# A change to a kernel

A Trainium2 kernel in raw Bass. Each change is traced through the code before it is run; then its result is given, and at the end why.

## The inputs

The reference program's inputs, by name, type and shape:

~~~text
x: float32 [4, 512, 256]
ctx_1024: float32 [4, 512, 256]
mask_SxS2_bk1: bool [512, 512]
L0_xattn_Wq: float32 [256, 256]
L0_xattn_bq: float32 [256]
L0_xattn_Wk: float32 [256, 256]
L0_xattn_bk: float32 [256]
L0_xattn_Wv: float32 [256, 256]
L0_xattn_bv: float32 [256]
L0_xattn_Wo: float32 [256, 256]
L0_xattn_bo: float32 [256]
L0_ffn_W1: float32 [8, 256, 1024]
L0_ffn_b1: float32 [8, 1024]
L0_ffn_W2: float32 [8, 1024, 256]
L0_ffn_b2: float32 [8, 256]
L0_ffn_Wr: float32 [256, 8]
L0_ffn_br: float32 [8]
L1_xattn_wq_w: float32 [256, 1024]
L1_xattn_wq_b: float32 [1024]
L1_xattn_wk_w: float32 [256, 1024]
L1_xattn_wk_b: float32 [1024]
L1_xattn_wv_w: float32 [256, 1024]
L1_xattn_wv_b: float32 [1024]
L1_xattn_mk: float32 [1, 128, 1024]
L1_xattn_mv: float32 [1, 128, 1024]
L1_xattn_wo_w: float32 [1024, 256]
L1_xattn_wo_b: float32 [256]
L1_ffn_qweights: int32 [6, 256, 256]
L1_ffn_scales: float32 [6, 256, 16]
L1_ffn_biases: float32 [6, 256]
L1_ffn_lora_a: float32 [6, 32, 256]
L1_ffn_lora_b: float32 [6, 256, 32]
L1_ffn_ln_gamma: float32 [3, 256]
L1_ffn_ln_beta: float32 [3, 256]
~~~

## The kernel

This version passes the check below. Parts that the changes do not touch are left out, as marked.

~~~python
from contextlib import ExitStack
import concourse.bass as bass
from concourse import mybir
F32 = mybir.dt.float32
F32R = mybir.dt.float32r
BF16 = mybir.dt.bfloat16
I32 = mybir.dt.int32
U32 = mybir.dt.uint32
U8 = mybir.dt.uint8
ALU = mybir.AluOpType
ACT = mybir.ActivationFunctionType
AX = mybir.AxisListType.X
P = 128
B, S, D = 4, 512, 256
NT = S // P
DC = D // P
N_TILES = B * NT
EPS = 1e-5
H0, DH0 = 16, 16
SLOT = 32
# ... lines 21 to 27 left out
PAIRS = H1 // 2
KT1 = NT + 1
NLIN, LR, GROUP = 6, 32, 16
E, FF = 8, 1024
FC = FF // P
# ... lines 33 to 35 left out
RING = 3
assert TILES % RING == 0
class Count:
    def __init__(self, sem, per, before=0, first=0):
        self.sem, self.per, self.before, self.first = sem, per, before, first
# ... lines 41 to 43 left out
    def wait(self, eng, b, n):
        at = self.at(b, n)
        if not isinstance(at, int) or at > 0:
            eng.wait_ge(self.sem, at)
# ... lines 48 to 53 left out
def attention0(nc, x_all, A, held):
    with ExitStack() as ctx:
        def sb(name, shape, dt=F32):
            return ctx.enter_context(nc.sbuf_tensor("a0_" + name, shape, dt))
        def ps(name, shape, dt=F32):
            return ctx.enter_context(nc.psum_tensor("a0_" + name, shape, dt))
        def sem(name):
            return ctx.enter_context(nc.semaphore("a0_" + name))
        M_BANKS = 3
        wq, wk = sb("wq", [P, DC, D]), sb("wk", [P, DC, D])
        wv = sb("wv", [P, DC, H0 * SLOT])
        wo = sb("wo", [P, NG0, D])
        bv = sb("bv", [P, H0 * SLOT])
# ... lines 67 to 79 left out
        stats = sb("stats", [P, NT, 6])
        mean_var = sb("mean_var", [P, NT, 2])
        rstd = sb("rstd", [P, NT])
        minus_half = sb("minus_half", [P, NT])
# ... lines 84 to 95 left out
        o_norm = sb("o_norm", [P, NG0, S])
# ... lines 97 to 120 left out
        FILLS = {"query": 1, "key": 1, "maximum": 1, "turn": 1, "rows": NT, "sums": 1}
        DVE_FILLS = {"maximum": 1, "rows": NT, "sums": 1}
        def fills(kinds, last_g=NG0 - 1):
            return sum(kinds.get(w, 0) for g in range(last_g + 1) for j in range(PARTS) for w in steps(g, j, True))
        BEFORE = NT + 2 + 2 + N_MAX + 1
        DVE_BEFORE = NT + 2 + N_MAX
        AT_END = 2 + 1 + NT // 2
        assert (fills(FILLS) + AT_END) % M_BANKS == 0
        x_in, weights_in, loaded = sem("x_in"), sem("weights_in"), sem("loaded")
        consts, prep = sem("consts"), sem("prep")
# ... lines 131 to 133 left out
        rstd_ready = Count(sem("rstd_ready"), 1)
        xn_ready = Count(sem("xn_ready"), 1)
        biased = Count(sem("biased"), 1)
        m_full = Count(sem("m_full"), fills(FILLS) + AT_END, BEFORE)
        m_free = Count(sem("m_free"), fills(DVE_FILLS) + AT_END, DVE_BEFORE)
# ... lines 139 to 148 left out
        norm_ready = Count(sem("norm_ready"), NG0)
        block = ctx.enter_context(nc.Block())
        class Fill:
            def __init__(self, start=0):
                self.n = start
            def bank(self):
                self.n += 1
                return p_m[:, (BEFORE + self.n - 1) % M_BANKS, :]
        @block.sync
        def _(sp):
# ... lines 159 to 171 left out
            def stack(b, half):
                at = 8 * (half % 2)
                for n, (stack, parts) in enumerate(halves):
                    split_ready.wait(sp, b, 2 * half + n + 1)
                    for k, part in enumerate(parts):
                        sp.dma_start(stack[DH0 * k:DH0 * (k + 1), at:at + G0, :].bitcast(F32),
                                     part[0:P // 2, n, :].bitcast(F32)).then_inc(stacked[0].sem, 16)
# ... lines 179 to 209 left out
        def _(pool):
# ... lines 211 to 223 left out
            def invert_deviation(b):
                stats_done.wait(pool, b, 3 + 3)
                pool.tensor_tensor(rstd[:], rstd[:], minus_half[:], ALU.pow).then_inc(rstd_ready.sem, 1)
            def bias(b):
                xn_ready.wait(pool, b, 1 + 1)
                xb = x_all[:, bass.ds((b + 1) * NT, NT), :]
# ... lines 230 to 238 left out
        def _(act):
# ... lines 240 to 244 left out
            def project(b, half, n, m):
# ... lines 246 to 249 left out
                for dst in (full, hi):
                    last = act.activation(dst[:, n, :], m, ACT.Identity, bias=bqk[:, n, at:at + 1],
                                          scale=(DH0 ** -0.5, 1.0)[n])
# ... lines 253 to 291 left out
        def _(dve):
            bv_slots = bv[:].rearrange("p (h s) -> p h s", s=SLOT)
            def begin_norm(b):
                xb = x_all[:, bass.ds((b + 1) * NT, NT), :]
                for t in range(NT):
                    last = dve.bn_stats(stats[:, t, :], xb[:, t, :])
                last.then_inc(stats_done.sem, 1)
                stats_done.wait_apart(dve, b, 3 + 1, x_in, 16)
                for t in range(NT):
                    last = dve.bn_aggr(mean_var[:, t, :], stats[:, t, :])
# ... lines 302 to 304 left out
            def end_norm(b):
                xb = x_all[:, bass.ds((b + 1) * NT, NT), :]
                rstd_ready.wait(dve, b, 1 + 1)
                for t in range(NT):
                    last = dve.tensor_scalar(xn[:, t, :], xb[:, t, :], mean_var[:, t, 0:1], rstd[:, t:t + 1],
# ... lines 310 to 348 left out
            def turn(b, ahead):
# ... lines 350 to 377 left out
                xb = x_all[:, bass.ds(b * NT, NT), :]
                biased.wait(dve, b, 1)
                for i in range(NT // 2):
                    m = fill.bank()
                    m_full.wait(dve, b, fill.n)
                    for k in range(2):
                        t = 2 * i + k
                        last = dve.scalar_tensor_tensor(out=xb[:, t, :], in0=m[:, D * k:D * (k + 1)],
# ... lines 386 to 420 left out
        def _(pe):
            class Banks(Fill):
# ... lines 423 to 425 left out
                def free(self, count=m_free, n=None):
                    if len(self.readers) >= M_BANKS:
                        before, at = self.readers[-M_BANKS]
                        before.wait(pe, self.b, at)
                    if n is None:
                        self.freed += 1
                        n = self.freed
                    self.readers.append((count, n))
                    return self.bank()
            def done(mm):
                mm.then_inc(m_full.sem, 1)
# ... lines 437 to 443 left out
            def project(b, banks, half, n):
# ... lines 445 to 450 left out
                w, src = ((wq, xn_t), (wk, ctx_t))[n]
# ... lines 452 to 501 left out
            def turn(b, ahead):
# ... lines 503 to 533 left out
                for i in range(NT // 2):
                    m = banks.free()
                    if i == 0:
                        norm_ready.wait(pe, b, NG0)
# ... lines 538 to 545 left out
            pe.wait_ge(consts, 2)
# ... lines 547 to 550 left out
            pe.wait_ge(loaded, 16 * 5)
# ... lines 552 to 554 left out
                maximum(-1, banks, NG0, i)
            turn_maxima(-1, banks, NG0)
            with pe.Fori(0, B - 1) as b:
                turn(b, True)
            turn(B - 1, False)
# ... lines 560 to 571 stand in the diff
        for dst, src in ((self.bqk[:], A["L1_bqk"]), (self.wq[:], A["L1_wq"]), (self.wk[:], A["L1_wk"]),
                         (self.wv[:], A["L1_wv"]),
# ... lines 574 to 579 stand in the diff
            return ctx.enter_context(nc.sbuf_tensor("a1_" + name, shape, dt))
        def ps(name, shape, dt=F32):
            return ctx.enter_context(nc.psum_tensor("a1_" + name, shape, dt))
        def sem(name):
            return ctx.enter_context(nc.semaphore("a1_" + name))
# ... lines 585 to 587 left out
        HD = H1 * DK
# ... lines 589 to 593 left out
        wq, wk, wv, bv, bo, bqk = held.wq, held.wk, held.wv, held.bv, held.bo, held.bqk
# ... lines 595 to 604 left out
        o_norm = sb("o_norm", [P, PAIRS, S])
# ... lines 606 to 615 left out
        before = small[:, 0:P]
# ... lines 617 to 623 left out
        over, steps_of = (small_2[:, at:at + E * STEPS_OF].rearrange("p (e k) -> p e k", e=E)
                          for at in (5 * N_TILES * E, 5 * N_TILES * E + E * STEPS_OF))
        yb = sb("yb", [P, RING * (TT + 1) * D])
        y = yb[:, 0:RING * TT * D].rearrange("p (r t d) -> p r t d", r=RING, t=TT)
        b2 = yb[:, RING * TT * D:RING * (TT + 1) * D].rearrange("p (r d) -> p r d", r=RING)
        wo = yb[:, 0:PAIRS * D].rearrange("p (a d) -> p a d", d=D)
        slot, gate, owner = sb("slot", [P, N_TILES], U32), sb("gate", [P, N_TILES]), sb("owner", [P, TILES], I32)
        wr = sb("wr", [P, DC, E])
        br = sb("br", [P, E])
# ... lines 633 to 641 stand in the diff
        ends = sb("ends", [P, 2, 2 * E])
        first = sb("first", [P, E])
        slot_f = sb("slot_f", [P, N_TILES])
        owner_f = sb("owner_f", [P, TILES])
        b1 = sb("b1", [P, RING, FC])
        ctx_t = sb("ctx_t", [P, DC, S])
        xn_t = sb("xn_t", [P, DC, S])
        stats = sb("stats", [P, NT, 6])
        mean_var = sb("mean_var", [P, NT, 2])
        rstd = sb("rstd", [P, NT])
# ... lines 652 to 662 left out
        M_BANKS = 3
        p_mo = ps("p_mo", [P, M_BANKS + 1, S])
        p_m, p_o = p_mo[:, 0:M_BANKS, :], p_mo[:, M_BANKS, :]
        p_h = p_s[:].rearrange("p a i n -> p (a i) n")
        p_y = p_mo[:, M_BANKS - 1:M_BANKS + 1, :]
# ... lines 668 to 670 left out
        cleared, e_filled, e_consts, e_loaded = sem("cleared"), sem("e_filled"), sem("e_consts"), sem("e_loaded")
# ... lines 672 to 681 left out
        h_ready = Count(sem("h_ready"), RING * FC)
# ... lines 683 to 692 left out
        ROW_FILLS = 2
        PER_MAX = 2 * (NT + 1)
        def steps(p, kt, ahead, behind):
# ... lines 696 to 708 left out
        FILLS = {"query": 1, "key": 1, "maximum": 1, "turn": 1, "value": 1, "rows": ROW_FILLS, "out": 1, "total": 1}
        DVE_FILLS = {"maximum": 1, "value": 1, "rows": ROW_FILLS, "out": 1, "total": 1}
        def fills(kinds, last_p=PAIRS - 1, last_kt=KT1 - 1):
            return sum(kinds.get(w, 0) for p in range(last_p + 1) for kt in range(KT1)
                       if p < last_p or kt <= last_kt for w in steps(p, kt, True, True))
        BEFORE = ROW_FILLS + 2 * BRING + 2 + RANK * (PER_MAX + 1)
        DVE_BEFORE = ROW_FILLS + 2 + RANK * PER_MAX
        PER = fills(FILLS)
        FIRST = NT + 1
        BASE, DVE_BASE = BEFORE - FIRST, DVE_BEFORE - FIRST
        assert PER % M_BANKS == 0
        loaded, filled_s, prep = sem("loaded"), sem("filled"), sem("prep")
# ... lines 721 to 724 left out
        rstd_ready = Count(sem("rstd_ready"), 1, first=1)
        xn_ready = Count(sem("xn_ready"), 1, first=1)
        biased = Count(sem("biased"), 1, first=1)
        m_full = Count(sem("m_full"), PER, BASE, first=1)
        m_free = Count(sem("m_free"), fills(DVE_FILLS), DVE_BASE, first=1)
# ... lines 730 to 738 left out
        pv_done = Count(sem("pv_done"), KT1 * PAIRS, first=1)
        tile_added = Count(sem("tile_added"), NT * PAIRS, first=1)
        o_read = Count(sem("o_read"), PAIRS, first=1)
        norm_ready = Count(sem("norm_ready"), PAIRS, first=1)
        OPENING = (("key", 0), ("values", 0), ("key", 1), ("values", 1), ("key", 2), ("rows", 0), ("query", 0), ("query", 1),
# ... lines 744 to 749 stand in the diff
                self.n = start
            def bank(self):
                self.n += 1
                return p_m[:, (BASE + self.n - 1) % M_BANKS, :]
        def key_halves(stack, of):
            return (of(stack[0:DK], 0), of(stack[DK:P], 1), of(stack[DK:P], 0), of(stack[0:DK], 1))
        @block.sync
        def _(sp):
            sp.dma_start(wr[:], A["L0_wr"]).then_inc(e_loaded, 16)
            sp.dma_start(br[:], A["L0_br"].partition_broadcast(P)).then_inc(e_loaded, 16)
            for dst, src in ((xn_t[:].rearrange("p c n -> p (c n)"), A["L1_mk"]), (mem_v[:], A["L1_mv"])):
                sp.dma_start(dst, src).then_inc(loaded, 16)
# ... lines 762 to 764 left out
            for i in range(ZERO_PARTS):
                sp.dma_start(A["x_slots"][i * part:(i + 1) * part, :].rearrange("(p r) d -> p (r d)", p=P),
                             zeros[:]).then_inc(cleared, 16)
# ... lines 768 to 783 left out
            sp.wait_ge(scattered, 16 * N_TILES)
# ... lines 785 to 788 left out
            for dst, part in zip(key_halves(mem_hl, lambda half, i: half[:, i].rearrange("p a n -> p (a n)")),
                                 (hi[0:P:2], hi[1:P:2], lo[0:P:2], lo[1:P:2])):
                sp.dma_start(dst.bitcast(F32), part.rearrange("p a n -> p (a n)").bitcast(F32)).then_inc(mem_in, 16)
# ... lines 792 to 802 left out
            def stack_key(p, n, landed):
                s = 2 * (p % HELD)
                for dst, part in zip(key_halves(k_hl, lambda half, i: half[:, s + i, :]),
                                     (hi[0:P:2], hi[1:P:2], lo[0:P:2], lo[1:P:2])):
                    sp.dma_start(dst.bitcast(F32), part[:, n, :].bitcast(F32)).then_inc(landed, 16)
                sp.dma_start(k_h1[0:DK, s:s + 2, :].bitcast(F32), hi[:, n, :].bitcast(F32)).then_inc(landed, 16)
            def stack(b, p):
                split_ready.wait(sp, b, 2 * p + 1)
                stack_query(p, 0, stacked.sem)
                split_ready.wait(sp, b, 2 * p + 2)
                stack_key(p, 1, stacked.sem)
# ... lines 814 to 818 left out
            def turn(b, ahead):
                for p in range(PAIRS):
                    if ahead or p + BRING < PAIRS:
                        stack(b, p + BRING)
                    if p == PAIRS - BRING - 1 and ahead:
                        m_full.wait(sp, b, fills(FILLS, p, 2))
# ... lines 825 to 830 stand in the diff
                stack_key(p, 1, k_first)
            for p in range(BRING):
                split_ready.wait(sp, -1, 2 * PAIRS + BRING + p + 1)
                stack_query(p, p % 2, q_first[p])
                if p:
                    bring_maxima(-1, PAIRS + p - 1)
            sp.wait_ge(y_stored.sem, 16 * TILES)
            sp.dma_start(wo, A["L1_wo"]).then_inc(wo_in, 16)
# ... lines 839 to 843 left out
        def _(pool):
# ... lines 845 to 857 left out
            def invert_deviation_of(u):
                pool.wait_ge(e_stats_done, 3 * u + 3)
                r = e_rstd[:, NT * u:NT * (u + 1)]
                pool.tensor_tensor(r, r, minus_half[:], ALU.pow).then_inc(e_rstd_ready, 1)
# ... lines 862 to 869 left out
            pool.wait_ge(cleared, 16 * ZERO_PARTS)
# ... lines 871 to 874 left out
            pool.wait_ge(scattered, 16 * N_TILES)
# ... lines 876 to 881 left out
            def invert_deviation(b):
                stats_done.wait(pool, b, 3 + 3)
                pool.tensor_tensor(rstd[:], rstd[:], minus_half[:], ALU.pow).then_inc(rstd_ready.sem, 1)
            def bias(b):
                xn_ready.wait(pool, b, 1 + 1)
                xb = x_all[:, bass.ds((b + 1) * NT, NT), :]
                pool.tensor_tensor(xb, xb, bo[:].unsqueeze(1).broadcast_to([P, NT, D]), ALU.add)\
                    .then_inc(biased.sem, 1)
            def add_tile(b, p, kt):
                if kt > 1:
                    tile_added.wait(pool, b, NT * p + kt - 1)
                pv_done.wait(pool, b, KT1 * p + kt + 1)
                pool.tensor_tensor(probs[:, kt], probs[:, kt - 1], probs[:, kt], ALU.add)\
                    .then_inc(tile_added.sem, 1)
            def turn(b, ahead):
# ... lines 897 to 902 stand in the diff
                        bias(b)
            pool.wait_ge(held.loaded, held.LOADS)
            pool.wait_ge(y_stored.sem, 16 * TILES)
            for t in range(N_TILES):
                if t == 2 * NT:
                    invert_deviation(-1)
                pool.indirect_dma_start(out=back[:, t, :], out_offset=None, in_=A["y_slots"],
                                        in_offset=bass.IndirectOffsetOnAxis(ap=slot[:, t:t + 1], axis=0))\
# ... lines 911 to 917 left out
        def _(act):
            for u in range(B):
# ... lines 920 to 922 left out
                for c in range(DC):
                    last = act.activation(e_xn_t[:, u % 2, c, :], p_h[:, 2 * (u % 2) + c, :], ACT.Copy)
                last.then_inc(copied, 1)
            act.wait_ge(shifted_ready, 1)
            act.activation(e_exps[:], shifted[:], ACT.Exp).then_inc(exps_ready, 1)
            with act.Fori(0, TURNS) as i:
                for r in range(RING):
                    for c in range(FC):
# ... lines 931 to 936 left out
                        act.activation(hidden[:, c % 4, :], p_h[:, c % 4, 0:CT], ACT.Gelu, bias=b1[:, r, c:c + 1])\
                           .then_inc(h_ready.sem, 1)
# ... lines 939 to 948 left out
            def exps(b, p, kt, total):
# ... lines 950 to 952 left out
                elif total:
                    m_full.wait(act, b, total)
                act.activation(probs[:, kt, :, :], p_s[:, (KT1 * p + kt) % 2, :, :], ACT.Exp).then_inc(exp_done.sem, 1)
            def read_output(b, p):
                pv_done.wait(act, b, KT1 * (p + 1))
                norm_ready.wait(act, b, p - 1)
                act.activation(o_raw[:, p % 2, :], p_o[:], ACT.Copy).then_inc(o_read.sem, 1)
            def turn(b, ahead, behind):
                fill = Fill(0 if behind else FIRST)
                for p in range(PAIRS):
                    total = None
                    for kt in range(KT1):
                        heads = 0
                        for what in steps(p, kt, ahead, behind):
                            if what in ("query", "key"):
                                m = fill.bank()
                                m_full.wait(act, b, fill.n)
# ... lines 970 to 1006 left out
        def _(dve):
            def measure(u):
                for t in range(NT * u, NT * (u + 1)):
                    last = dve.bn_stats(e_stats[:, t, :], x_all[:, t, :])
                last.then_inc(e_stats_done, 1)
                dve.wait_ge(e_stats_done, 3 * u + 1)
                for t in range(NT * u, NT * (u + 1)):
                    last = dve.bn_aggr(e_mean_var[:, t, :], e_stats[:, t, :])
                last.then_inc(e_stats_done, 1)
                dve.wait_ge(e_stats_done, 3 * u + 2)
                dve.tensor_scalar(e_rstd[:, NT * u:NT * (u + 1)], e_mean_var[:, NT * u:NT * (u + 1), 1], EPS, None,
                                  ALU.add).then_inc(e_stats_done, 1)
            def scale_rows(u):
                dve.wait_ge(e_rstd_ready, u + 1)
                for t in range(NT * u, NT * (u + 1)):
                    last = dve.tensor_scalar(xn_all[:, t, :], x_all[:, t, :], e_mean_var[:, t, 0:1], e_rstd[:, t:t + 1],
                                             ALU.subtract, ALU.mult)
                last.then_inc(e_xn_ready, 1)
# ... lines 1025 to 1081 left out
            with dve.Fori(0, TURNS) as i:
                for r in range(RING):
# ... lines 1084 to 1088 left out
                    dve.tensor_tensor(y[:, r, :, :], p_y[:, :, 0:D], b2[:, r, :].unsqueeze(1).broadcast_to([P, TT, D]),
                                      ALU.add).then_inc(y_ready.sem, 1)
            def combine(u):
                dve.wait_ge(gathered[u], 16 * NT)
                for t in range(NT * u, NT * (u + 1)):
                    dve.scalar_tensor_tensor(out=x_all[:, t, :], in0=back[:, t, :], scalar=gate[:, t:t + 1],
                                             in1=x_all[:, t, :], op0=ALU.mult, op1=ALU.add).then_inc(combined, 1)
            def begin_norm(b):
                xb = x_all[:, bass.ds((b + 1) * NT, NT), :]
                for t in range(NT):
                    last = dve.bn_stats(stats[:, t, :], xb[:, t, :])
                last.then_inc(stats_done.sem, 1)
                stats_done.wait_apart(dve, b, 3 + 1, prep, 3)
                for t in range(NT):
                    last = dve.bn_aggr(mean_var[:, t, :], stats[:, t, :])
                last.then_inc(stats_done.sem, 1)
                stats_done.wait(dve, b, 3 + 2)
                dve.tensor_scalar(rstd[:], mean_var[:, :, 1], EPS, None, ALU.add).then_inc(stats_done.sem, 1)
            def end_norm(b):
                xb = x_all[:, bass.ds((b + 1) * NT, NT), :]
                rstd_ready.wait(dve, b, 1 + 1)
                for t in range(NT):
                    last = dve.tensor_scalar(xn[:, t, :], xb[:, t, :], mean_var[:, t, 0:1], rstd[:, t:t + 1],
                                             ALU.subtract, ALU.mult)
                last.then_inc(xn_ready.sem, 1)
            def turned_rows(b, fill):
                width = S // ROW_FILLS
                for i in range(ROW_FILLS):
                    m = fill.bank()
                    m_full.wait(dve, b, fill.n)
                    dve.tensor_copy(xn_t[:, :, width * i:width * (i + 1)],
                                    m.rearrange("p (c n) -> p c n", c=DC)).then_inc(m_free.sem, 1)
            def values(b, fill, group, half):
                m = fill.bank()
                m_full.wait(dve, b, fill.n)
                cols = bv[:, 2 * P * (group % 4):2 * P * (group % 4 + 1)]
                dve.tensor_tensor(v[:, group % 2, 2 * half:2 * half + 2, :], m.rearrange("p (t d) -> p t d", t=2),
                                  cols.unsqueeze(1).broadcast_to([P, 2, 2 * P]), ALU.add).then_inc(m_free.sem, 1)
# ... lines 1127 to 1137 left out
            def maximum(b, fill, i):
                m = fill.bank()
                m_full.wait(dve, b, fill.n)
                head, t = i % 2, i // 2
                if t < NT:
                    dve.tensor_reduce(max_ctx[:, NT * head + t:NT * head + t + 1], m, AX, ALU.max)\
                       .then_inc(m_free.sem, 1)
                else:
                    dve.tensor_reduce(max_mem[:, NT * head:NT * (head + 1)],
                                      m.rearrange("p (t n) -> p t n", n=MEM), AX, ALU.max)\
                       .then_inc(m_free.sem, 1)
            def join_maxima(b, done):
                m_free.wait(dve, b, done)
                dve.tensor_tensor(mx[:], max_ctx[:], max_mem[:], ALU.max).then_inc(mx_ready.sem, 1)
            def turn_maxima(b, fill, p):
                m = fill.bank()
                m_full.wait(dve, b, fill.n)
# ... lines 1155 to 1157 left out
            def normalize(b, p, m, n, freed):
                norm_ready.wait(dve, b, p)
                m_full.wait(dve, b, n)
                dve.reciprocal(recip[:], m).then_inc(m_free.sem, 1)
                m_free.wait(dve, b, freed)
                o_read.wait(dve, b, p + 1)
                dve.tensor_tensor(o_norm[:, p % PAIRS, :], o_raw[:, p % 2, :], recip[:], ALU.mult).then_inc(norm_ready.sem, 1)
            def add_output(b, fill, t, back):
                m = fill.bank()
                if t == 0:
                    biased.wait(dve, b, 1 - back)
# ... lines 1169 to 1174 stand in the diff
                for p in range(PAIRS):
                    i = half = 0
                    for kt in range(KT1):
                        for what in steps(p, kt, ahead, behind):
                            freed += DVE_FILLS.get(what, 0)
                            if what == "times_v" and kt == 4 and (p or behind):
                                normalize(b, p - 1, *total)
                            elif what == "total":
                                m = fill.bank()
# ... lines 1184 to 1196 left out
                            elif what == "rows":
                                turned_rows(b, fill)
                            elif what in ("query", "key"):
                                split(b, p + BRING, ("query", "key").index(what), fill.bank())
                    if ahead and p == PAIRS - 6:
# ... lines 1202 to 1212 stand in the diff
                m = fill.bank()
                hi_ready.wait(dve, -1, 2 * PAIRS + order + 1)
                dve.scalar_tensor_tensor(out=lo[:, at, :], in0=m, scalar=bqk[:, n, p:p + 1],
                                         in1=hi[:, at, :].bitcast(F32), op0=ALU.add, op1=ALU.subtract)\
                   .then_inc(split_ready.sem, 1)
            dve.wait_ge(mem_in, 16 * KEY_PARTS)
            fill = Fill(PER - BASE)
            for what, p in OPENING:
# ... lines 1221 to 1230 left out
                elif what == "query":
# ... lines 1232 to 1235 left out
                    elif p == 1:
                        combine(2)
                        combine(3)
                        dve.wait_ge(combined, N_TILES)
# ... lines 1240 to 1249 left out
        def _(pe):
# ... lines 1251 to 1306 left out
            class Banks(Fill):
# ... lines 1308 to 1310 left out
                def free(self, count=m_free, n=None):
                    if len(self.readers) >= M_BANKS:
                        before, at = self.readers[-M_BANKS]
                        before.wait(pe, self.b, at)
                    if n is None:
                        self.freed += 1
                        n = self.freed
                    self.readers.append((count, n))
                    return self.bank()
            def done(mm):
                mm.then_inc(m_full.sem, 1)
            def turn_rows(b, banks):
                xn_ready.wait(pe, b, 1 + 1)
                each = NT // ROW_FILLS
# ... lines 1325 to 1331 left out
            def project(b, banks, p, n):
# ... lines 1333 to 1338 left out
                w, src = ((wq, xn_t), (wk, ctx_t))[n]
# ... lines 1340 to 1352 left out
            def maximum(b, banks, p, i, first=None):
                head, t = i % 2, i // 2
                s = 2 * (p % HELD) + head
                rows = slice(DK * head, DK * (head + 1))
# ... lines 1357 to 1405 left out
            def total(b, banks, p):
# ... lines 1407 to 1410 left out
                done(mm)
            def project_out(b, banks, t):
                m = banks.free()
                if t == 0:
                    norm_ready.wait(pe, b, 0)
                for p in range(PAIRS):
# ... lines 1417 to 1422 stand in the diff
                    banks = Banks(b, readers=((m_free, -1), (m_free, 0), (nm_ready, RANK)))
                else:
                    banks = Banks(b, FIRST, FIRST, ((m_free, FIRST - 1), (m_free, FIRST), (nm_ready, RANK)))
                for p in range(PAIRS):
                    i = half = 0
                    first = None
                    for kt in range(KT1):
                        head = 0
                        for what in steps(p, kt, ahead, behind):
# ... lines 1432 to 1448 left out
                            elif what == "total":
                                total(b, banks, p - 1)
                            elif what == "out":
                                project_out(b, banks, kt - 1)
                            elif what == "rows":
# ... lines 1454 to 1462 stand in the diff
                w, src = ((wq, xn_t), (wk, ctx_t))[n]
                for c in range(DC):
                    mm = pe.matmul(m, w[:, c, P * p:P * (p + 1)], src[:, c, :], start=(c == 0), stop=(c == DC - 1))
                done(mm)
            pe.wait_ge(held.loaded, held.LOADS)
# ... lines 1468 to 1471 left out
            for what, p in OPENING:
# ... lines 1473 to 1478 left out
                elif what == "query":
                    if p == 0:
                        m_free.wait(pe, -1, banks.freed)
# ... lines 1482 to 1492 left out
def feed_forward1(nc, x_all, A, held):
    with ExitStack() as ctx:
        def sb(name, shape, dt=F32):
            return ctx.enter_context(nc.sbuf_tensor("f1_" + name, shape, dt))
        def ps(name, shape, dt=F32):
            return ctx.enter_context(nc.psum_tensor("f1_" + name, shape, dt))
# ... lines 1499 to 1508 stand in the diff
        minus_half = sb("minus_half", [P, NT])
        h = sb("h", [P, B, NT, D])
# ... lines 1511 to 1540 stand in the diff
                sp.dma_start(A["out"][u].rearrange("(t p) d -> p t d", p=P),
                             x_all[:, u * NT:(u + 1) * NT, :]).then_inc(stored, 16)
            sp.wait_ge(stored, 16 * B)
        @block.gpsimd
        def _(pool):
            pool.memset(ident[:], 0.0)
            pool.memset(minus_half[:], -0.5).then_inc(cleared, 1)
            pool.wait_ge(cleared, 1)
            pool.affine_select(out=ident[:], in_=ident[:], compare_op=ALU.not_equal, fill=1.0, base=0,
                               pattern=[[-1, P]], channel_multiplier=1).then_inc(consts, 1)
            def invert_deviation(blk, u):
                pool.wait_ge(stats_done, 3 * norms_before(blk, u) + 3)
                pool.tensor_tensor(rstd[:, u, :], rstd[:, u, :], minus_half[:], ALU.pow).then_inc(rstd_ready, 1)
            def add_bias(blk, u):
# ... lines 1555 to 1562 stand in the diff
                    add_bias(blk, u)
                    if u:
                        invert_deviation(blk, u - 1)
                invert_deviation(blk, B - 1)
            for u in range(B):
                pool.wait_ge(biased, B * (BLOCKS - 1) + u + 1)
                xu = x_all[:, u * NT:(u + 1) * NT, :]
                pool.tensor_tensor(xu, xu, h[:, u], ALU.add).then_inc(joined, 1)
        @block.scalar
        def _(act):
            act.wait_ge(loaded, LOADS)
            for k, (blk, second, u) in enumerate(STEPS):
                act.wait_ge(t_full, k + 1)
                for c in range(DC):
                    if second:
                        last = act.activation(y_t[:, u, c, :], p_t[:, k % 2, c, :], ACT.Gelu,
                                              bias=beta[:, blk, c:c + 1], scale=gamma[:, blk, c:c + 1])
                    else:
                        last = act.activation(h_t[:, u, c, :], p_t[:, k % 2, c, :], ACT.Copy)
                last.then_inc(t_read, 1)
        @block.vector
        def _(dve):
            def measure(blk, u, src):
                n = 3 * norms_before(blk, u)
                for t in range(NT):
                    last = dve.bn_stats(stats[:, u, t, :], src[:, t, :])
                last.then_inc(stats_done, 1)
                dve.wait_ge(stats_done, n + 1)
                for t in range(NT):
                    last = dve.bn_aggr(mean_var[:, u, t, :], stats[:, u, t, :])
                last.then_inc(stats_done, 1)
# ... lines 1594 to 1623 stand in the diff
                    dve.tensor_tensor(y[:, u], p_y[:, k % 2], bias[:, 2 * blk, :].unsqueeze(1).broadcast_to([P, NT, D]),
                                      ALU.add).then_inc(lin_read, 1)
                    dve.wait_ge(lin_read, k + 1)
                    measure(blk, u, y[:, u])
                    scale_rows(blk, u, y[:, u], y[:, u], y_ready)
                    continue
                if blk < BLOCKS - 1:
                    dve.wait_ge(biased, B * blk + u + 1)
                    into = h[:, u]
                else:
                    dve.wait_ge(joined, u + 1)
                    into = x_of(u)
                dve.wait_ge(lin_full, k + 1)
                dve.tensor_tensor(into, p_y[:, k % 2], into, ALU.add).then_inc(lin_read, 1)
# ... lines 1638 to 1651 stand in the diff
                if second:
                    pe.wait_ge(y_ready, B * blk + u + 1)
                elif blk == 0:
                    pe.wait_ge(h_ready, u + 1)
                else:
# ... lines 1657 to 1659 left out
                for t in range(NT):
                    for c in range(DC):
                        mm = pe.transpose(p_t[:, k % 2, c, P * t:P * (t + 1)], src[:, u, t, P * c:P * (c + 1)], ident[:])
                mm.then_inc(t_full, 1)
            def linear(k):
# ... lines 1665 to 1672 stand in the diff
                    for c in range(DC):
                        mm = pe.matmul(p_y[:, k % 2, t, :], src_t[:, u, c, P * t:P * (t + 1)], w[:, lin, c, :],
                                       start=(c == 0), stop=(c == DC - 1))
                mm.then_inc(lin_full, 1)
            turn(0)
            for k in range(len(STEPS)):
                if k + 1 < len(STEPS):
                    turn(k + 1)
                linear(k)
def build(nc, A, stages):
    with ExitStack() as ctx:
# ... lines 1684 to 1692 stand in the diff
    def rows(w):
        return np.ascontiguousarray(w.reshape(-1, P, w.shape[-1]).transpose(1, 0, 2))
    out = {"x": a["x"]}
    out["ctx_t"] = np.ascontiguousarray(a["ctx_1024"].reshape(B, S, DC, P).transpose(0, 3, 2, 1))
    mask = a["mask_SxS2_bk1"]
    out["mask"] = np.ascontiguousarray(np.stack([rows(mask), rows(np.ascontiguousarray(mask.T))], axis=1))
    turned = lambda w: w.reshape(-1, 4, 4, DH0).transpose(0, 1, 3, 2).reshape(-1, D)
    out["L0_wq"] = rows(turned(a["L0_xattn_Wq"].T))
    out["L0_wk"] = rows(turned(a["L0_xattn_Wk"].T))
    wv = np.zeros((D, H0, SLOT), np.float32)
    wv[:, :, :DH0] = a["L0_xattn_Wv"].T.reshape(D, H0, DH0)
    out["L0_wv"] = rows(wv.reshape(D, H0 * SLOT))
    bv = np.zeros((H0, SLOT), np.float32)
# ... lines 1706 to 1708 left out
    wo = np.zeros((H0, SLOT, D), np.float32)
# ... lines 1710 to 1726 left out
    out["L1_bqk"] = np.ascontiguousarray(
        np.stack([paired(a["L1_xattn_wq_b"]).reshape(PAIRS, P),
                  paired(a["L1_xattn_wk_b"]).reshape(PAIRS, P)]).transpose(2, 0, 1))
    out["L1_mk"] = np.ascontiguousarray(
        paired(a["L1_xattn_mk"][0]).reshape(MEM, PAIRS, P).transpose(2, 1, 0)).reshape(P, PAIRS * MEM)
    out["L1_mv"] = a["L1_xattn_mv"].reshape(MEM, H1 * DK)
    out["f1_q"] = np.ascontiguousarray(
# ... lines 1734 to 1741 stand in the diff
    return out
STAGES = (attention0, mixture_attention1, feed_forward1)
def program(nc, arrays):
    A = {k: nc.dram_tensor("in_" + k, v.shape, U8 if v.dtype == bool else mybir.dt.from_np(v.dtype),
                              kind="ExternalInput").ap()
# ... lines 1747 to 1749 left out
        A[name] = nc.dram_tensor(name, [TILES * CT, D], F32, kind="Internal").ap()
# ... lines 1751 to 1759 left out
~~~

## The check

Each version is built for the chip and then run in the instruction-level simulator with its race detector on. The run must end, and the outputs must be finite and agree with the reference within bounds. A version can fail by a data race, a semaphore race, a deadlock, NaN or inf, wrong values, a read of memory that it has not written, or a refusal by the build. The simulator fills memory that was never written with NaN and refuses most reads of bytes that still belong to an earlier tile.

## Change 1, to the kernel above

~~~diff
--- before.py
+++ after.py
@@ -560,12 +560,25 @@
 class Attention1Weights:
     HD = H1 * DK
     LOADS = 16 * 6
+    FFN_LOADS = 16 * 3
     def __init__(self, nc, ctx):
         def sb(name, shape):
             return ctx.enter_context(nc.sbuf_tensor("a1_" + name, shape, F32))
-        self.wq, self.wk, self.wv = (sb(name, [P, DC, self.HD]) for name in ("wq", "wk", "wv"))
+        each, lins = DC * self.HD, NLIN * DC * D
+        space = sb("space", [P, 3 * each])
+        assert 3 * each == 2 * lins
+        self.wq, self.wk, self.wv = (space[:, each * i:each * (i + 1)].rearrange("p (c n) -> p c n", c=DC)
+                                     for i in range(3))
+        steps, scale = (space[:, lins * i:lins * (i + 1)].rearrange("p (l c d) -> p l c d", l=NLIN, c=DC)
+                        for i in range(2))
+        self.quant, self.steps, self.scale = steps.bitcast(I32), steps, scale
         self.bv = sb("bv", [P, self.HD])
+        self.lora = self.bv[0:LR * NLIN // 2, :].rearrange("p (k l d) -> p k l d", k=2, l=2)
         self.bo = sb("bo", [P, D])
+        self.stats = sb("row_stats", [P, N_TILES, 6])
+        self.mean_var = sb("row_mean_var", [P, N_TILES, 2])
+        self.rstd = sb("row_rstd", [P, N_TILES])
+        self.ffn_in = ctx.enter_context(nc.semaphore("a1_ffn_in"))
         self.bqk = sb("bqk", [P, 2, PAIRS])
         self.loaded = ctx.enter_context(nc.semaphore("a1_weights_in"))
     def load(self, sp, A):
@@ -574,6 +587,9 @@
                          (self.bv[:], A["L1_bv"].partition_broadcast(P)),
                          (self.bo[:], A["L1_bo"].partition_broadcast(P))):
             sp.dma_start(dst, src).then_inc(self.loaded, 16)
+    def load_feed_forward(self, sp, A):
+        for dst, src in ((self.quant, A["f1_q"]), (self.scale, A["f1_scale"]), (self.bv[0:LR * NLIN // 2, :], A["f1_lora"])):
+            sp.dma_start(dst, src).then_inc(self.ffn_in, 16)
 def mixture_attention1(nc, x_all, A, held):
     with ExitStack() as ctx:
         def sb(name, shape, dt=F32):
@@ -633,9 +649,7 @@
         ident = sb("ident", [P, P])
         ones = sb("ones", [P, P])
         minus_half = sb("minus_half", [P, NT])
-        e_stats = sb("e_stats", [P, N_TILES, 6])
-        e_mean_var = sb("e_mean_var", [P, N_TILES, 2])
-        e_rstd = sb("e_rstd", [P, N_TILES])
+        e_stats, e_mean_var, e_rstd = held.stats, held.mean_var, held.rstd
         top = sb("top", [P, N_TILES])
         e_total = sb("e_total", [P, N_TILES])
         chosen = sb("chosen", [P, N_TILES])
@@ -744,6 +758,7 @@
                    ("maxima", 0), ("query", 2), ("maxima", 1))
         OPENING_FILLS = {"values": 1, "rows": ROW_FILLS, "maxima": PER_MAX + 1}
         bqk_ready, wo_in = sem("bqk_ready"), sem("wo_in")
+        last_out, f_stats_done, f_scaled, f_ready = sem("last_out"), sem("f_stats_done"), sem("f_scaled"), sem("f_ready")
         block = ctx.enter_context(nc.Block())
         class Fill:
             def __init__(self, start=0):
@@ -825,6 +840,10 @@
                         sp.dma_start(ctx_t[:], A["ctx_t"][b + 1]).then_inc(ctx_in.sem, 16)
                     if ahead or p + RANK < PAIRS:
                         bring_maxima(b, p + RANK)
+                    if not ahead and p == PAIRS - 4:
+                        m_full.wait(sp, b, fills(FILLS, p, 2))
+                        m_free.wait(sp, b, fills(DVE_FILLS, p, 2))
+                        held.load_feed_forward(sp, A)
             sp.wait_ge(filled_s, 2)
             for p in range(BRING):
                 split_ready.wait(sp, -1, 2 * PAIRS + p + 1)
@@ -897,6 +916,10 @@
                 for p in range(PAIRS):
                     if ahead and p == PAIRS - 5:
                         invert_deviation(b)
+                    if not ahead and p == PAIRS - 1:
+                        pool.wait_ge(f_stats_done, 3)
+                        r = e_rstd[:, 0:N_TILES - NT].rearrange("p (u t) -> p u t", t=NT)
+                        pool.tensor_tensor(r, r, minus_half[:].unsqueeze(1).broadcast_to([P, B - 1, NT]), ALU.pow)
                     for kt in range(1, KT1):
                         add_tile(b, p, kt)
                     if ahead and p == PAIRS - 2:
@@ -1169,6 +1192,39 @@
                 m_full.wait(dve, b, fill.n)
                 xb = x_all[:, bass.ds((b - back) * NT, NT), :]
                 dve.tensor_tensor(xb[:, t, :], xb[:, t, :], m[:, 0:D], ALU.add).then_inc(m_free.sem, 1)
+            def measure_ahead(b):
+                m_free.wait(dve, b, fills(DVE_FILLS, 1))
+                for t in range(N_TILES - NT):
+                    last = dve.bn_stats(e_stats[:, t, :], x_all[:, t, :])
+                last.then_inc(f_stats_done, 1)
+                dve.wait_ge(f_stats_done, 1)
+                for t in range(N_TILES - NT):
+                    last = dve.bn_aggr(e_mean_var[:, t, :], e_stats[:, t, :])
+                last.then_inc(f_stats_done, 1)
+                dve.wait_ge(f_stats_done, 2)
+                dve.tensor_scalar(e_rstd[:, 0:N_TILES - NT], e_mean_var[:, 0:N_TILES - NT, 1], EPS, None,
+                                  ALU.add).then_inc(f_stats_done, 1)
+            def dequantize():
+                dve.wait_ge(held.ffn_in, held.FFN_LOADS)
+                for lin in range(NLIN):
+                    dve.tensor_scalar(held.steps[:, lin], held.quant[:, lin], 1.0 / 7.5, -1.0, ALU.mult, ALU.add)\
+                       .then_inc(f_scaled, 1)
+                for lin in range(NLIN):
+                    dve.wait_ge(f_scaled, lin + 1)
+                    dve.tensor_tensor(held.scale[:, lin], held.steps[:, lin], held.scale[:, lin], ALU.mult)\
+                       .then_inc(f_ready, 1)
+            def add_lora(b, fill, lin):
+                m = fill.bank()
+                m_full.wait(dve, b, fill.n)
+                dve.wait_ge(f_ready, lin + 1)
+                w = held.scale[:, lin]
+                dve.tensor_tensor(w, w, m.rearrange("p (c d) -> p c d", c=DC), ALU.add).then_inc(m_free.sem, 1)
+            def add_last_output(b, t):
+                if t == 0:
+                    biased.wait(dve, b, 1)
+                dve.wait_ge(last_out, t + 1)
+                xb = x_all[:, NT * b + t, :]
+                dve.tensor_tensor(xb, xb, p_h[:, t, 0:D], ALU.add)
             def turn(b, ahead, behind):
                 fill = Fill(0 if behind else FIRST)
                 freed = 0 if behind else FIRST
@@ -1202,11 +1258,17 @@
                         begin_norm(b)
                     if ahead and p == PAIRS - 5:
                         end_norm(b)
+                    if not ahead and p == PAIRS - 3:
+                        measure_ahead(b)
+                    if not ahead and p == PAIRS - 2:
+                        dequantize()
                 if not ahead:
                     m = fill.bank()
                     normalize(b, PAIRS - 1, m, fill.n, freed + 1)
+                    for lin in range(NLIN):
+                        add_lora(b, fill, lin)
                     for t in range(NT):
-                        add_output(b, fill, t, 0)
+                        add_last_output(b, t)
             def open_split(n, p, at, order, freed):
                 if freed:
                     dve.wait_ge(*freed)
@@ -1417,6 +1479,21 @@
                     mm = pe.matmul(m[:, 0:D], o_norm[:, p, P * t:P * (t + 1)], wo[:, p, :],
                                    start=(p == 0), stop=(p == PAIRS - 1))
                 done(mm)
+            def lora(banks, lin):
+                m = banks.free()
+                rows = slice(LR * (lin // 2), LR * (lin // 2 + 1))
+                for c in range(DC):
+                    mm = pe.matmul(m[:, D * c:D * (c + 1)], held.lora[rows, 0, lin % 2, P * c:P * (c + 1)],
+                                   held.lora[rows, 1, lin % 2, :], start=True, stop=True)
+                done(mm)
+            def project_last(b, t, pairs):
+                for p in pairs:
+                    if t == 0 and p == PAIRS - 2 or p == PAIRS - 1:
+                        norm_ready.wait(pe, b, p + 1)
+                    mm = pe.matmul(p_h[:, t, 0:D], o_norm[:, p, P * t:P * (t + 1)], wo[:, p, :],
+                                   start=(p == 0), stop=(p == PAIRS - 1))
+                if PAIRS - 1 in pairs:
+                    mm.then_inc(last_out, 1)
             def turn(b, ahead, behind):
                 nm_ready.wait(pe, b, RANK)
                 if behind:
@@ -1454,9 +1531,18 @@
                                 turn_rows(b, banks)
                 if not ahead:
                     times_v(b, PAIRS - 1, KT1 - 1)
+                    for t in range(2):
+                        project_last(b, t, range(PAIRS - 1))
                     total(b, banks, PAIRS - 1)
+                    pe.wait_ge(held.ffn_in, held.FFN_LOADS)
+                    for lin in range(2):
+                        lora(banks, lin)
+                    for t in range(2, NT):
+                        project_last(b, t, range(PAIRS - 1))
+                    for lin in range(2, NLIN):
+                        lora(banks, lin)
                     for t in range(NT):
-                        project_out(b + 1, banks, t)
+                        project_last(b, t, (PAIRS - 1,))
                 assert not ahead or (banks.n == m_full.per and banks.freed == m_free.per)
             def open_project(n, p, order):
                 m = banks.free(split_ready, 2 * PAIRS + order + 1)
@@ -1499,10 +1585,7 @@
         def sem(name):
             return ctx.enter_context(nc.semaphore("f1_" + name))
         BLOCKS = NLIN // 2
-        quant = sb("quant", [P, NLIN, DC, D], I32)
-        scale = sb("scale", [P, NLIN, DC, D])
-        lora_a, lora_b = sb("lora_a", [LR, NLIN, D]), sb("lora_b", [LR, NLIN, D])
-        w = sb("w", [P, NLIN, DC, D])
+        w = held.scale
         bias = sb("bias", [P, NLIN, D])
         gamma, beta = sb("gamma", [P, BLOCKS, DC]), sb("beta", [P, BLOCKS, DC])
         ident = sb("ident", [P, P])
@@ -1511,30 +1594,24 @@
         h_t = sb("h_t", [P, B, DC, S])
         y = sb("y", [P, B, NT, D])
         y_t = sb("y_t", [P, B, DC, S])
-        stats = sb("stats", [P, B, NT, 6])
-        mean_var = sb("mean_var", [P, B, NT, 2])
-        rstd = sb("rstd", [P, B, NT])
+        stats, mean_var = (t[:].rearrange("p (u t) k -> p u t k", u=B) for t in (held.stats, held.mean_var))
+        rstd = held.rstd[:].rearrange("p (u t) -> p u t", u=B)
         p_t = ps("p_t", [P, 2, DC, S])
         p_y = ps("p_y", [P, 2, NT, D])
         STEPS = [(blk, second, u) for blk in range(BLOCKS) for second in range(2) for u in range(B)]
-        FIRST_LOADS, LOADS = 16 * 4, 16 * 5
-        cleared, consts, first_in, loaded = sem("cleared"), sem("consts"), sem("first_in"), sem("loaded")
-        dequant, lora_full, w_ready = sem("dequant"), sem("lora_full"), sem("w_ready")
+        LOADS = 16 * 3
+        cleared, consts, loaded = sem("cleared"), sem("consts"), sem("loaded")
         stats_done, rstd_ready = sem("stats_done"), sem("rstd_ready")
         h_ready, y_ready = sem("h_ready"), sem("y_ready")
         t_full, t_read, lin_full, lin_read = sem("t_full"), sem("t_read"), sem("lin_full"), sem("lin_read")
         biased, joined, stored = sem("biased"), sem("joined"), sem("stored")
         block = ctx.enter_context(nc.Block())
         def norms_before(blk, u):
-            return B * (blk + 1) + u
+            return B * (blk + 1) + u - (B - 1)
         @block.sync
         def _(sp):
-            for dst, src in ((lora_a[:], A["f1_la"]), (lora_b[:], A["f1_lb"]), (quant[:, 0], A["f1_q"][:, 0]),
-                             (scale[:, 0], A["f1_scale"][:, 0])):
-                sp.dma_start(dst, src).then_inc(first_in, 16)
             sp.dma_start(bias[:].rearrange("p l d -> p (l d)"), A["f1_bias"].partition_broadcast(P)).then_inc(loaded, 16)
-            for dst, src in ((gamma[:], A["f1_gamma"]), (beta[:], A["f1_beta"]), (quant[:, 1:], A["f1_q"][:, 1:]),
-                             (scale[:, 1:], A["f1_scale"][:, 1:])):
+            for dst, src in ((gamma[:], A["f1_gamma"]), (beta[:], A["f1_beta"])):
                 sp.dma_start(dst, src).then_inc(loaded, 16)
             for u in range(B):
                 sp.wait_ge(lin_read, len(STEPS) - B + u + 1)
@@ -1555,8 +1632,7 @@
                 pool.wait_ge(t_full, 2 * B * blk + u + 1)
                 pool.tensor_tensor(h[:, u], h[:, u], bias[:, 2 * blk + 1, :].unsqueeze(1).broadcast_to([P, NT, D]),
                                    ALU.add).then_inc(biased, 1)
-            for u in range(B):
-                invert_deviation(-1, u)
+            invert_deviation(-1, B - 1)
             pool.wait_ge(loaded, LOADS)
             for blk in range(BLOCKS):
                 for u in range(B):
@@ -1594,30 +1670,19 @@
                 dve.wait_ge(stats_done, n + 2)
                 dve.tensor_scalar(rstd[:, u, :], mean_var[:, u, :, 1], EPS, None, ALU.add).then_inc(stats_done, 1)
             def scale_rows(blk, u, src, dst, ready):
-                dve.wait_ge(rstd_ready, norms_before(blk, u) + 1)
+                if norms_before(blk, u) >= 0:
+                    dve.wait_ge(rstd_ready, norms_before(blk, u) + 1)
                 for t in range(NT):
                     last = dve.tensor_scalar(dst[:, t, :], src[:, t, :], mean_var[:, u, t, 0:1],
                                              rstd[:, u, t:t + 1], ALU.subtract, ALU.mult)
                 last.then_inc(ready, 1)
             def x_of(u):
                 return x_all[:, u * NT:(u + 1) * NT, :]
-            def dequantize(lin):
-                dve.tensor_scalar(w[:, lin], quant[:, lin], 1.0 / 7.5, -1.0, ALU.mult, ALU.add).then_inc(dequant, 1)
-                dve.wait_ge(dequant, 2 * lin + 1)
-                dve.tensor_tensor(w[:, lin], w[:, lin], scale[:, lin], ALU.mult).then_inc(dequant, 1)
-                dve.wait_ge(dequant, 2 * lin + 2)
-                dve.wait_ge(lora_full, lin + 1)
-                dve.tensor_tensor(w[:, lin], w[:, lin], p_y[:, lin % 2, 0:DC, :], ALU.add).then_inc(w_ready, 1)
             for u in range(B):
-                measure(-1, u, x_of(u))
-                if u:
-                    scale_rows(-1, u - 1, x_of(u - 1), h[:, u - 1], h_ready)
-            scale_rows(-1, B - 1, x_of(B - 1), h[:, B - 1], h_ready)
-            dve.wait_ge(first_in, FIRST_LOADS)
-            dequantize(0)
+                if u == 2:
+                    measure(-1, B - 1, x_of(B - 1))
+                scale_rows(-1, u, x_of(u), h[:, u], h_ready)
             dve.wait_ge(loaded, LOADS)
-            for lin in range(1, NLIN):
-                dequantize(lin)
             for k, (blk, second, u) in enumerate(STEPS):
                 if not second:
                     dve.wait_ge(lin_full, k + 1)
@@ -1638,14 +1703,6 @@
         @block.tensor
         def _(pe):
             pe.wait_ge(consts, 1)
-            pe.wait_ge(first_in, FIRST_LOADS)
-            for lin in range(NLIN):
-                if lin >= 2:
-                    pe.wait_ge(w_ready, lin - 1)
-                for c in range(DC):
-                    mm = pe.matmul(p_y[:, lin % 2, c, :], lora_a[:, lin, P * c:P * (c + 1)], lora_b[:, lin, :],
-                                   start=True, stop=True)
-                mm.then_inc(lora_full, 1)
             def turn(k):
                 blk, second, u = STEPS[k]
                 src = (h, y)[second]
@@ -1665,8 +1722,6 @@
                 blk, second, u = STEPS[k]
                 lin, src_t = 2 * blk + second, (h_t, y_t)[second]
                 pe.wait_ge(t_read, k + 1)
-                if k == 0:
-                    pe.wait_ge(w_ready, NLIN)
                 if k >= 2:
                     pe.wait_ge(lin_read, k - 1)
                 for t in range(NT):
@@ -1684,9 +1739,8 @@
         x_all = ctx.enter_context(nc.sbuf_tensor("x_all", [P, N_TILES, D], F32))
         with ExitStack() as held_ctx:
             held = Attention1Weights(nc, held_ctx)
-            for stage in stages[:-1]:
+            for stage in stages:
                 stage(nc, x_all, A, held)
-        stages[-1](nc, x_all, A, None)
 def lay_out(inputs):
     import numpy as np
     a = {k: np.asarray(v) for k, v in inputs.items()}
@@ -1734,8 +1788,9 @@
         a["L1_ffn_qweights"].reshape(NLIN, D, DC, P).transpose(3, 0, 2, 1))
     out["f1_scale"] = np.ascontiguousarray(
         np.repeat(a["L1_ffn_scales"], GROUP, axis=2).reshape(NLIN, D, DC, P).transpose(3, 0, 2, 1))
-    out["f1_la"] = np.ascontiguousarray(a["L1_ffn_lora_a"].transpose(1, 0, 2))
-    out["f1_lb"] = np.ascontiguousarray(a["L1_ffn_lora_b"].transpose(2, 0, 1))
+    lora = np.stack([a["L1_ffn_lora_a"].transpose(1, 0, 2), a["L1_ffn_lora_b"].transpose(2, 0, 1)], axis=1)
+    out["f1_lora"] = np.ascontiguousarray(
+        lora.reshape(LR, 2, NLIN // 2, 2, D).transpose(2, 0, 1, 3, 4)).reshape(NLIN // 2 * LR, 4 * D)
     out["f1_bias"] = a["L1_ffn_biases"].reshape(-1)
     for k in ("gamma", "beta"):
         out["f1_" + k] = np.ascontiguousarray(a["L1_ffn_ln_" + k].reshape(NLIN // 2, DC, P).transpose(2, 0, 1))
~~~

### Trace

1. The hunks, in order.
 - `Attention1Weights`: one `space` tensor carries wq, wk, wv and, over the same bytes, `quant`/`steps` and `scale`. `lora` lies over `bv[0:96]`. Row statistics and `ffn_in` are added.
 - `load_feed_forward`: three DMAs, `ffn_in` to 48.
 - `e_stats`, `e_mean_var`, `e_rstd` become the held tensors.
 - Semaphores `last_out`, `f_stats_done`, `f_scaled`, `f_ready` are added.
 - SP issues the early load at `p == PAIRS - 4`; Pool runs an early pow at `p == PAIRS - 1`.
 - DVE: `measure_ahead`, `dequantize`, `add_lora`, `add_last_output`, and their places in `turn`.
 - PE: `lora`, `project_last` into `p_h`, and the tail of `turn`.
 - feed_forward1: own weights, LoRA and dequantize removed; `norms_before` shifted by B-1; LOADS 48.
 - `build` keeps held for all stages; `lay_out` packs `f1_lora`.

2. Sizes. lins = 6·2·256 = 3072 and 3·each = 6144, so each = 2048, HD = 1024. bv slices of 2P for `group % 4` also give 1024 columns. P = 128 per pair gives PAIRS = 8. wq is columns 0..2047, wk 2048..4095, wv 4096..6143; steps is 0..3071, scale 3072..6143. `bv[0:96]` with k=2, l=2 leaves d=256. The LoRA array goes [r,k,g,l,d] to [g,r,k,l,d], so lin = 2g + l sits on rows 32g, as `rows` and `lin % 2` read it.

3. Does the load overwrite weights still in use? OPENING brings queries and keys 0, 1, 2, so BRING = 3, and maxima 0, 1, so RANK = 2. The last projection, pair 7, is at p = 4. SP waits for `fills(FILLS, 4, 2)`. The same count guards the overwrite of `ctx_t` in an ahead turn, where pair 7's key must have been read; `stack` takes query before key, so the query is covered too. Values presumably read `ctx_t` as well, though the step list is left out. The `m_free` wait covers DVE reads of bv. Steps through p = 4 that serve the current batch are all present in the last turn. If a "rows" fill fell inside that count, the wait would only move to a later fill of p = 4 or 5, which does not depend on `ffn_in`. No cycle is seen.

4. Statistics. `measure_ahead` runs after p = 5 and reads tiles 0..11. Batch 2's output is added by `add_output` early in the turn, on the same engine, and `m_free.wait(dve, b, fills(DVE_FILLS, 1))` covers those adds if the "out" steps lie in p <= 1. `f_stats_done` goes 1, 2, 3; Pool waits for 3. The operand [P,12] viewed as [P,3,4] matches `minus_half` broadcast. The pow has no increment; its reader is in the next block, as is the reader of `add_last_output`. Whether a Block's end drains the engines is not printed. Nothing in this block reads either.

5. Counts in feed_forward1. `norms_before(-1, 3)` = 0, so `measure` waits 1, 2, Pool waits 3, and `scale_rows` waits for `rstd_ready` 1. `norms_before(0, 0)` = 1, waits at 4, 5, 6. For u = 0..2 the value is negative and no wait is made, since the pow was in the earlier block. LOADS counts bias, gamma and beta: 48. The removed `w_ready` waits go with weights finished in the earlier block.

6. Dequantize. `ffn_in` 48 is the full count of three DMAs. `steps[:, lin]` is written over `quant[:, lin]` element for element, with identical addresses, so the shifted overlap hazard of the 2-port mode (the Trainium skill, VectorE page) does not arise. `f_scaled` lin+1 guards the product, `f_ready` lin+1 guards the add. Closed.

7. LoRA banks. PE order in m banks: total(7), lora 0..5. DVE takes total(7) with `fill.bank()`, then six `add_lora`. Equal. Each lora puts two 256-column products in one bank, both with start=True and nothing accumulated later, so a cleared bit costs nothing. Operand rows start at partition 0, 32 or 64, legal row groups. Different row tiles writing one bank would need care, but three banks rotate and `free` waits for the reader three back.

8. `project_last` banks. `p_h` is four banks, t = 0..3. times_v(7, 4) needs the last exp, index 39; ACT finishes index 38 before it, so both halves of `p_s` are read. The partial sum over p = 0..6 stays in bank t and pair 7 adds to it; no other start=True touches those banks. DVE reads bank t only after `last_out` t+1. Closed.

9. `project_last` reads of `o_norm`. At t = 0 the matmuls of p = 0..5 have no wait; only p = 6 has `norm_ready.wait(pe, b, 7)`. Who orders `o_norm[0..5]` before them? The output chain: `read_output(b, 6)` waits `norm_ready.wait(act, b, 5)`, which means pairs 0..4 are normalized, and the reuse of `p_o` by pair 7 needs o_read 7. Pairs 0..4 are therefore covered. Is pair 5?

10. Pair 5 is normalized by DVE at p = 6, kt = 4. Its `norm_ready` increment brings the count to 6. Searching for something PE meets after that:
 - In p = 6 and 7 of the last turn there are no projections (p+3 > 7) and no maxima (p+2 > 7), so the m fills are total(5), total(6), then total(7) after the first two `project_last` calls.
 - total(6) waits for the reader three back, a fill of p = 5. Even lora 0 waits only on total(5)'s reciprocal, which increments before the multiply into `o_norm`.
 - Pool's `f_stats_done` 3 comes from `measure_ahead`, after p = 5, before pair 5's normalize.
 - ACT's wait for count 6 is in `read_output(b, 7)`, after times_v(7, 4), and is not a condition of PE's first tail matmuls.
 So the matmul t = 0, p = 5 reads `o_norm[:, 5]` with no printed edge from the DVE write. In the old code `project_out(b + 1, ...)` waited for all of `norm_ready` before its first matmul. The bodies of `times_v` and the score steps are left out; a wait there could close this.

11. Deadlock at the tail: PE waits norm_ready 7, which needs total(6) and o_read 7, both earlier. DVE's dequantize waits only for DMAs and for its own `f_scaled`. normalize(7) needs total(7) and times_v(7, 4). lora 3 needs add_lora(0), which follows normalize(7). No cycle.

12. Weighing. Weight overwrite, counts, layout, banks and the statistics shift all close or lean on modest inferences. One access stays open: PE's read of pair 5 of `o_norm` before the `norm_ready` wait placed one matmul too late. By time the write is likely earlier, but by semaphores nothing printed orders it, and a race detector goes by order. The forecast is a data race, with real weight on a pass if a left-out wait covers pair 5.

Verdict before the run: it fails with a data race (chance of passing: 48 in 100).

### Result

The version failed with a data race.

~~~text
RaceCondition: Single-core race (core 0)
READ(a1_o_norm) without proper synchronization with prior op WRITE(a1_o_norm) which is DVE instruction #1443, but this READ is only synchronized with DVE instructions through #1416.
Prior Instruction I-6474 : DVE TensorTensor wait:S[a1_o_read]>=30 out=[dt.float32@a1_o_norm_set+2560:[[4096, 128], [1, 512]]] in=[dt.float32@a1_o_raw_set+512:[[1024, 128], [1, 512]], dt.float32@a1_recip_set:[[512, 128], [1, 512]]] op=AluOpType.mult  update:S[a1_norm_ready]++1
Current Instruction I-9457 :  PE Matmult out=[dt.float32@a1_p_s_set:[[2048, 128], [1, 256]]] in=[dt.float32@a1_yb_set+1280:[[2304, 128], [1, 256]], dt.float32@a1_o_norm_set+2560:[[4096, 128], [1, 128]]] start_tensor_calc=False stop_tensor_calc=False tile_size=(128, 128) tile_position=(0, 0) 
~~~

## Trying a fix

Step 10 found it: `o_norm_set+2560` is 5·512, pair 5, `yb_set+1280` is `wo[:, 5]`. DVE #1443 writes it; PE's I-9457 is ordered only through #1416. The first `project_last` read needs `norm_ready` 6, which the patch adds at its consumer; later tiles inherit it.

~~~diff
--- before.py
+++ after.py
@@ -1489,5 +1489,5 @@
             def project_last(b, t, pairs):
                 for p in pairs:
-                    if t == 0 and p == PAIRS - 2 or p == PAIRS - 1:
+                    if t == 0 and p >= PAIRS - 3 or p == PAIRS - 1:
                         norm_ready.wait(pe, b, p + 1)
                     mm = pe.matmul(p_h[:, t, 0:D], o_norm[:, p, P * t:P * (t + 1)], wo[:, p, :],
~~~

At t = 0 the matmul of pair 5 now waits for `norm_ready` 6, and pair 6 still waits for 7. Pair 5's normalize needs total(5) and earlier output reads, all issued by PE before the tail, so no cycle appears. Pairs 0 to 4 precede the reported read without complaint. No count or space changes. The remaining risk is a fault hidden behind this one, in the LoRA tail or across the block boundary into `feed_forward1`. Chance of passing: 85 in 100.

The patched version passed the check.

The pass confirms that the wait for count 6 orders the reported read and that no further fault shows in the check; no chip ran it. It cures the fault, giving up only the chance to issue pair 5's first matmul earlier; pairs 0 to 4 still run ahead. The forecast's "all issued by PE" is false of the output reads: `read_output` runs on ACT. The first read of `project_last` is of pair 0; the read that needs count 6 is the first one of pair 5.

## Why change 1 failed

The rule is the race detector's: a read on one engine must be ordered after the other engine's write. Before the change, `norm_ready.wait(pe, b, 0)` under `project_out(b + 1, banks, t)` protected these matmuls, since it waited for all eight pairs. By the Trainium skill's architecture page, engines run in parallel and synchronize only through semaphores. A chip could therefore read stale pair 5 data if DVE lagged; this was not run.

The trace in hindsight. Steps 9 and 10 decided it, and they hold. Step 10 rested on left-out bodies of `times_v` and the score steps; the result settles that they hold no wait that orders pair 5. Steps 3 and 4 leaned on the left-out step lists for the place of "values", "rows" and "out". The patched version's pass found no race there in the simulator, which settles nothing about the chip.

To carry over. When a loop that waited once for all producers is split so that early terms run ahead, check for every term which semaphore count reaches the reader before that term, above all the last one issued before the first explicit wait.
